# A change to a kernel

A Trainium2 kernel in Tile for eight cores. Each change is traced through the code before it is run; then its result is given, and at the end why.

## The inputs

From the reference program:

~~~python
kernel_name = 'mk_flamingo_gated_d1_seqx_r8_e5e71d'
~~~

The reference program's inputs, by name, type and shape, before any split over the cores:

~~~text
x: bfloat16 [32, 128, 128]
ctx_2048: bfloat16 [32, 128, 256]
mask_BxS2_fk1: bfloat16 [32, 128]
g_xattn: bfloat16 [1]
g_ffn: bfloat16 [1]
L0_xattn_W_src: bfloat16 [256, 256]
L0_xattn_b_src: bfloat16 [256]
L0_xattn_W_tgt: bfloat16 [128, 128]
L0_xattn_b_tgt: bfloat16 [128]
L0_xattn_W_out: bfloat16 [128, 256]
L0_xattn_b_out: bfloat16 [128]
L0_ffn_router_w: bfloat16 [8, 128]
L0_ffn_w1: bfloat16 [8, 128, 512]
L0_ffn_w2: bfloat16 [8, 512, 128]
~~~

## The kernel

This version passes the check below.

~~~python
import concourse.bass as bass
from concourse import mybir
BF = mybir.dt.bfloat16
F32 = mybir.dt.float32
I32 = mybir.dt.int32
AF = mybir.ActivationFunctionType
OP = mybir.AluOpType
AX = mybir.AxisListType
ALL = ("core_a", "core_b", "hbm")
NEG = -30000.0
NB = 4
def input_shard_spec():
    return {
        "x": (ALL, None, None),
        "ctx_2048": (ALL, None, None),
        "mask_BxS2_fk1": (ALL, None),
    }
def kernel(tc, ins, outs):
    nc = tc.nc
    out = outs[0][:, :, :]
    ins = {k: (v[:] if len(v.shape) == 1 else v[tuple(slice(None) for _ in v.shape)]) for k, v in ins.items()}
    with (
        tc.manual_schedule(),
        tc.sbuf_pool(name="const", bufs=1) as cp,
        tc.sbuf_pool(name="work", bufs=2) as wp,
        tc.psum_pool(name="ps", bufs=2) as pp,
    ):
        body(tc, nc, out, ins, cp, wp, pp)
def body(tc, nc, out, ins, cp, wp, pp):
    mm = nc.tensor.matmul
    tr = nc.tensor.transpose
    def sm(dt=F32):
        return pp.tile([128, 512 if dt == F32 else 1024], dt, name="sm", bufs=4)
    def big():
        return pp.tile([128, 8, 128], F32, name="big", bufs=2)
    x_sb = [cp.tile([128, 2, 128], BF, name=f"x_sb{g}") for g in range(2)]
    ctx_sb = cp.tile([128, NB, 256], BF, name="ctx_sb")
    ws_sb = cp.tile([128, 2, 256], BF, name="ws_sb")
    wt_sb = cp.tile([128, 128], BF, name="wt_sb")
    wo_sb = cp.tile([128, 256], BF, name="wo_sb")
    rowsA = cp.tile([128, 128], BF, name="rowsA")
    rowsK = cp.tile([128, 128], BF, name="rowsK")
    rowsB = cp.tile([128, 128], BF, name="rowsB")
    dum = cp.tile([128, 512], BF, name="dum")
    ident = cp.tile([128, 128], BF, name="ident")
    hm8 = cp.tile([128, 8], BF, name="hm8")
    hmf = cp.tile([128, 8, 128], BF, name="hmf")
    ones = cp.tile([128, 128], BF, name="ones")
    epsc = cp.tile([128, 1], F32, name="epsc")
    mhalf = cp.tile([128, 2], F32, name="mhalf")
    w1_sb = [cp.tile([128, 2, 512], BF, name=f"w1_{i}") for i in range(4)]
    w2_sb = [cp.tile([128, 2, 4, 128], BF, name=f"w2_{i}") for i in range(4)]
    wsb = cp.tile([128, 512], BF, name="wsb")
    wtT = cp.tile([128, 128], BF, name="wtT")
    cT = cp.tile([128, 2, NB, 128], BF, name="cT")
    colA = cp.tile([128, 8], F32, name="colA")
    colK = cp.tile([128, 2], F32, name="colK")
    tmb = cp.tile([128, NB * 128], BF, name="tmb")
    mbias = cp.tile([128, NB], F32, name="mbias")
    KT = cp.tile([128, NB, 128], BF, name="KT")
    V = cp.tile([128, NB, 8, 17], BF, name="V")
    xnT = [cp.tile([128, 256], BF, name=f"xnT{g}") for g in range(2)]
    QT = [cp.tile([128, 256], BF, name=f"QT{g}") for g in range(2)]
    qe = [cp.tile([128, 8, 128], BF, name=f"qe{b}") for b in range(NB)]
    rwT = cp.tile([128, 8], BF, name="rwT")
    gt = cp.tile([128, 2], F32, name="gt")
    rowsG = cp.tile([128, 128], BF, name="rowsG")
    woG = cp.tile([128, 256], BF, name="woG")
    x2nT = [cp.tile([128, 256], BF, name=f"x2nT{g}") for g in range(2)]
    acc = [cp.tile([128, 2, 128], F32, name=f"acc{g}") for g in range(2)]
    cw = [cp.tile([128, 2, 8], F32, name=f"cw{g}") for g in range(2)]
    bad = cp.tile([128, 32], BF, name="bad")
    mine = [cp.tile([128, 260], BF, name="mine0"), cp.tile([128, 256], BF, name="mine1")]
    every = [cp.tile([128, 8, 260], BF, name="every0"), cp.tile([128, 8, 256], BF, name="every1")]
    unsafe = cp.tile([1, 1], I32, name="unsafe")
    nc.scalar.preload_act_table_set("natural_log_exp_and_others")
    nc.vector.memset(rowsA[:], 0.0)
    nc.vector.memset(rowsK[:], 0.0)
    nc.vector.memset(rowsB[:], 0.0)
    nc.vector.memset(dum[:], 0.0)
    nc.vector.memset(epsc[:], 1e-5)
    nc.vector.memset(mhalf[:], -0.5)
    nc.vector.memset(ones[:], 1.0)
    def load_x(g):
        nc.sync.dma_start(
            out=x_sb[g][:], in_=ins["x"][2 * g:2 * g + 2].rearrange("b (q i) d -> (b q) i d", i=2)
        )
    load_x(0)
    nc.sync.dma_start(out=ctx_sb[:], in_=ins["ctx_2048"].rearrange("b s f -> s b f"))
    nc.sync.dma_start(out=ws_sb[:], in_=ins["L0_xattn_W_src"].rearrange("(k o) f -> o k f", o=128))
    nc.sync.dma_start(out=rowsA[0:4, :], in_=ins["mask_BxS2_fk1"])
    nc.sync.dma_start(out=wt_sb[:], in_=ins["L0_xattn_W_tgt"])
    nc.sync.dma_start(out=rowsA[4:5, :], in_=ins["L0_xattn_b_tgt"].unsqueeze(0))
    nc.sync.dma_start(out=rowsK[0:2, :], in_=ins["L0_xattn_b_src"].rearrange("(k p) -> k p", p=128))
    load_x(1)
    nc.sync.dma_start(out=wo_sb[:], in_=ins["L0_xattn_W_out"])
    nc.sync.dma_start(out=rowsB[9:10, 0:1], in_=ins["g_xattn"].unsqueeze(0))
    nc.sync.dma_start(out=rowsB[9:10, 1:2], in_=ins["g_ffn"].unsqueeze(0))
    nc.sync.dma_start(out=rowsB[0:1, :], in_=ins["L0_xattn_b_out"].unsqueeze(0))
    nc.sync.dma_start(out=rowsB[1:9, :], in_=ins["L0_ffn_router_w"])
    for i in range(4):
        es = slice(2 * i, 2 * i + 2)
        nc.sync.dma_start(out=w1_sb[i][:], in_=ins["L0_ffn_w1"][es].rearrange("e d h -> d e h"))
        nc.sync.dma_start(out=w2_sb[i][:], in_=ins["L0_ffn_w2"][es].rearrange("e (p c) d -> p e c d", c=4))
    nc.gpsimd.memset(ident[:], 0.0)
    nc.gpsimd.affine_select(
        out=ident[:], in_=ident[:], compare_op=OP.not_equal, fill=1.0, base=0,
        pattern=[[-1, 128]], channel_multiplier=1,
    )
    nc.gpsimd.memset(hm8[:], 0.25)
    nc.gpsimd.affine_select(
        out=hm8[:], in_=hm8[:], compare_op=OP.is_ge, fill=0.0, base=0,
        pattern=[[-16, 8]], channel_multiplier=1,
    )
    nc.gpsimd.affine_select(
        out=hm8[:], in_=hm8[:], compare_op=OP.is_ge, fill=0.0, base=15,
        pattern=[[16, 8]], channel_multiplier=-1,
    )
    nc.gpsimd.memset(V[:, :, :, 16], 1.0)
    nc.gpsimd.memset(mine[0][:], 0.0)
    nc.scalar.copy(hmf[:], hm8[:].unsqueeze(2).broadcast_to([128, 8, 128]))
    def filler(n, t=None, w=512):
        t = t or sm()
        for _ in range(n):
            mm(t[:, 0:w], dum[:, 0:128], dum[:, 0:w], start=True, stop=True)
    pd = big()
    filler(5, pd[:].rearrange("p h t -> p (h t)"))
    def stats(src, mv):
        st = wp.tile([128, 6], F32, name="st", bufs=4)
        nc.vector.bn_stats(st[:], src)
        nc.vector.bn_aggr(mv, st[:])
    def rstd_act(mv):
        ln = wp.tile([128, 2], F32, name="ln")
        nc.scalar.activation(ln[:], mv[:, :, 1], AF.Ln, bias=epsc[:])
        rs = wp.tile([128, 2], F32, name="rs")
        nc.scalar.activation(rs[:], ln[:], AF.Exp, scale=-0.5)
        return rs
    def rstd_pool(mv):
        ve = wp.tile([128, 2], F32, name="ve")
        nc.vector.tensor_scalar_add(ve[:], mv[:, :, 1], 1e-5)
        rs = wp.tile([128, 2], F32, name="rs")
        nc.gpsimd.tensor_tensor(rs[:], ve[:], mhalf[:], op=OP.pow)
        return rs
    def ln1(g):
        mv = wp.tile([128, 2, 2], F32, name="mv")
        for i in range(2):
            stats(x_sb[g][:, i, :], mv[:, i, :])
        rs = rstd_act(mv)
        xn = wp.tile([128, 2, 128], BF, name="xn")
        for i in range(2):
            nc.vector.tensor_scalar(
                xn[:, i, :], x_sb[g][:, i, :], mv[:, i, 0:1], rs[:, i:i + 1], op0=OP.subtract, op1=OP.mult
            )
        return xn
    def ln1_T(g, xn):
        px = sm(BF)
        for i in range(2):
            tr(px[:, i * 128:(i + 1) * 128], xn[:, i, :], ident[:])
        nc.vector.tensor_copy(
            xnT[g][:].rearrange("d (p i) -> d i p", i=2), px[:, 0:256].rearrange("d (i p) -> d i p", i=2)
        )
    def q_proj(g):
        pq = sm()
        mm(pq[:, 0:256], wtT[:], xnT[g][:], start=True, stop=True)
        return pq
    def q_evac(g, pq, i):
        r = slice(i * 128, (i + 1) * 128)
        nc.vector.scalar_tensor_tensor(
            QT[g][:, r], pq[:, r], colA[:, 4:5], tmb[:, g * 256 + i * 128:g * 256 + (i + 1) * 128],
            op0=OP.add, op1=OP.mult,
        )
    def q_expand(b, eng):
        g, i = divmod(b, 2)
        eng.tensor_tensor(
            qe[b][:], QT[g][:, i * 128:(i + 1) * 128].unsqueeze(1).broadcast_to([128, 8, 128]), hmf[:], op=OP.mult
        )
    def wsT(j, k):
        o = (j * 2 + k) * 128
        return wsb[:, o:o + 128]
    pc = sm(BF)
    xn0 = ln1(0)
    for j in range(2):
        for b in range(NB):
            o = (j * 4 + b) * 128
            tr(pc[:, o:o + 128], ctx_sb[:, b, j * 128:(j + 1) * 128], ident[:])
    nc.scalar.copy(cT[:, 0].rearrange("p b s -> p (b s)"), pc[:, 0:512])
    pw = sm(BF)
    for j in range(2):
        for k in range(2):
            o = (j * 2 + k) * 128
            tr(pw[:, o:o + 128], ws_sb[:, k, j * 128:(j + 1) * 128], ident[:])
    nc.scalar.copy(wsb[:], pw[:, 0:512])
    ln1_T(0, xn0)
    tr(pw[:, 512:640], wt_sb[:], ident[:])
    nc.vector.tensor_copy(wtT[:], pw[:, 512:640])
    nc.vector.tensor_copy(cT[:, 1].rearrange("p b s -> p (b s)"), pc[:, 512:1024])
    pcol = sm(BF)
    tr(pcol[:, 0:128], rowsA[:], ident[:])
    nc.vector.tensor_copy(colA[:, 0:5], pcol[:, 0:5])
    nc.vector.tensor_scalar(mbias[:], colA[:, 0:4], 0.0, NEG, op0=OP.is_equal, op1=OP.mult)
    pm = sm()
    for b in range(NB):
        mm(pm[:, b * 128:(b + 1) * 128], ident[:, b:b + 1].broadcast_to([128, 128]), rowsA[:], start=True, stop=True)
    nc.scalar.copy(tmb[:], pm[:])
    pq = q_proj(0)
    tr(pcol[:, 128:256], rowsK[:], ident[:])
    nc.vector.tensor_copy(colK[:], pcol[:, 128:130])
    q_evac(0, pq, 0)
    q_expand(0, nc.vector)
    q_evac(0, pq, 1)
    kv = big()
    for j in range(2):
        mm(kv[:, 0:4, :], wsT(j, 0), cT[:, j].rearrange("p b s -> p (b s)"), start=(j == 0), stop=(j == 1))
    nc.scalar.activation(KT[:], kv[:, 0:4, :], AF.Identity, bias=colK[:, 0:1])
    for b in range(NB):
        for j in range(2):
            mm(kv[:, 4 + b, :], cT[:, j, b, :], wsT(j, 1), start=(j == 0), stop=(j == 1))
    nc.scalar.copy(V[:, :, :, 0:16], kv[:, 4:8, :].rearrange("p b (h d) -> p b h d", h=8))
    def scores(b, nmT=None, selr=None):
        ST = big()
        for g in range(2):
            gs = slice(g * 4, g * 4 + 4)
            mm(ST[:, gs, :], KT[:, b, :], qe[b][:, gs, :], start=True, stop=nmT is None)
            if nmT is not None:
                for h in range(g * 4, g * 4 + 4):
                    mm(ST[:, h, :], selr[:, h, :], nmT[:], start=False, stop=(h % 4 == 3))
        return ST
    def probs(b, ST):
        P = wp.tile([128, 8, 128], BF, name="P", bufs=3)
        nc.scalar.activation(P[:], ST[:], AF.Exp, bias=mbias[:, b:b + 1])
        return P
    def weighted(b, P, pu):
        o = (b % 2) * 136
        for h in range(8):
            mm(pu[:, o + h * 17:o + h * 17 + 17], P[:, h, :], V[:, b, h, :], start=True, stop=True)
    def normalise(b, pu):
        o = (b % 2) * 136
        u3 = pu[:, o:o + 136].rearrange("p (h d) -> p h d", d=17)
        rd = wp.tile([128, 8], F32, name="rd")
        nc.vector.reciprocal(rd[:], u3[:, :, 16])
        un = wp.tile([128, 8, 16], BF, name="un")
        nc.vector.tensor_tensor(
            un[:], u3[:, :, 0:16], rd[:].unsqueeze(2).broadcast_to([128, 8, 16]), op=OP.mult
        )
        return un
    def guard(g, pu):
        u3 = pu[:, 0:272].rearrange("p (h d) -> p h d", d=17)
        cl = wp.tile([128, 16], F32, name="cl")
        nc.vector.tensor_scalar(cl[:], u3[:, :, 16], 1e30, 1e-30, op0=OP.min, op1=OP.max)
        nc.vector.tensor_tensor(bad[:, g * 16:g * 16 + 16], cl[:], u3[:, :, 16], op=OP.not_equal)
    def u_T(b, un, pt, uT):
        i = b % 2
        tr(pt[:, i * 128:(i + 1) * 128], un[:].rearrange("p h d -> p (h d)"), ident[:])
        nc.vector.tensor_scalar_add(uT[:, i * 128:(i + 1) * 128], pt[:, i * 128:(i + 1) * 128], colK[:, 1:2])
    def resid(g):
        pa = sm()
        mm(pa[:, 0:256], ident[:], x_sb[g][:].rearrange("p i d -> p (i d)"), start=True, stop=False)
        mm(
            pa[:, 0:256], ident[:, 0:1].broadcast_to([128, 128]),
            rowsG[:].unsqueeze(1).broadcast_to([128, 2, 128]), start=False, stop=False,
        )
        for i in range(2):
            mm(pa[:, i * 128:i * 128 + 128], xnT[g][:, i::2], woG[:, 0:128], start=False, stop=False)
        return pa
    def project(g, pa, uT):
        for i in range(2):
            r = slice(i * 128, i * 128 + 128)
            mm(pa[:, r], uT[:, i::2], woG[:, 128:256], start=False, stop=(i == 1))
    def ln2(g, pa, rstd):
        mv = wp.tile([128, 2, 2], F32, name="mv2")
        for i in range(2):
            stats(pa[:, i * 128:i * 128 + 128], mv[:, i, :])
        rs = rstd(mv)
        nc.scalar.copy(acc[g][:].rearrange("p i d -> p (i d)"), pa[:, 0:256])
        x2n = wp.tile([128, 2, 128], BF, name="x2n")
        for i in range(2):
            nc.vector.tensor_scalar(
                x2n[:, i, :], pa[:, i * 128:i * 128 + 128], mv[:, i, 0:1], rs[:, i:i + 1],
                op0=OP.subtract, op1=OP.mult,
            )
        return x2n
    def x2_T(g, x2n):
        pt2 = sm(BF)
        for i in range(2):
            tr(pt2[:, i * 128:(i + 1) * 128], x2n[:, i, :], ident[:])
        nc.vector.tensor_copy(x2nT[g][:], pt2[:, 0:256])
    def logits(g):
        pl = sm()
        for i in range(2):
            mm(pl[:, i * 8:i * 8 + 8], x2nT[g][:, i * 128:i * 128 + 128], rwT[:], start=True, stop=True)
        return pl
    def router(g, pl):
        lg = wp.tile([128, 2, 8], F32, name="lg")
        nc.vector.tensor_copy(lg[:].rearrange("p b e -> p (b e)"), pl[:, 0:16])
        m8 = wp.tile([128, 2, 8], F32, name="m8")
        dl = wp.tile([128, 2, 8], F32, name="dl")
        mr = wp.tile([128, 2, 8], F32, name="mr")
        for i in range(2):
            nc.vector.max(m8[:, i, :], lg[:, i, :])
        nc.vector.tensor_tensor(dl[:], lg[:], m8[:, :, 0:1].broadcast_to([128, 2, 8]), op=OP.subtract)
        th = wp.tile([128, 2, 8], F32, name="th")
        nc.scalar.activation(th[:], dl[:], AF.Tanh, scale=0.5)
        nc.vector.memset(m8[:, :, 2:8], 3.0e38)
        for i in range(2):
            nc.vector.match_replace(mr[:, i, :], m8[:, i, :], lg[:, i, :], -3.0e38)
        sel = wp.tile([128, 2, 8], F32, name="sel")
        nc.vector.tensor_tensor(sel[:], mr[:], lg[:], op=OP.not_equal)
        den = wp.tile([128, 2, 8], F32, name="den")
        nc.vector.tensor_scalar(den[:], th[:], -1.0, 1.0, op0=OP.mult, op1=OP.add)
        nc.vector.reciprocal(den[:], den[:])
        ex = wp.tile([128, 2, 8], F32, name="ex")
        nc.vector.scalar_tensor_tensor(ex[:], th[:], 1.0, den[:], op0=OP.add, op1=OP.mult)
        es = wp.tile([128, 2, 8], F32, name="es")
        nc.vector.tensor_tensor(es[:], ex[:], sel[:], op=OP.mult)
        s1 = wp.tile([128, 2, 2], F32, name="s1")
        nc.vector.tensor_reduce(s1[:, 0, :], ex[:], axis=AX.X, op=OP.add)
        nc.vector.tensor_reduce(s1[:, 1, :], es[:], axis=AX.X, op=OP.add)
        s2 = wp.tile([128, 2], F32, name="s2")
        nc.vector.scalar_tensor_tensor(s2[:], s1[:, 0, :], 1e-9, s1[:, 1, :], op0=OP.mult, op1=OP.add)
        nc.vector.reciprocal(s2[:], s2[:])
        nc.vector.scalar_tensor_tensor(
            cw[g][:], es[:], gt[:, 1:2], s2[:].unsqueeze(2).broadcast_to([128, 2, 8]), op0=OP.mult, op1=OP.mult
        )
    def mm1(g, e):
        hp = big()
        hp4 = hp[:].rearrange("p (c i) t -> p c (i t)", c=4)
        for c in range(4):
            mm(hp4[:, c, :], w1_sb[e // 2][:, e % 2, c::4], x2nT[g][:], start=True, stop=True)
        hs = wp.tile([128, 4, 256], BF, name="hs", bufs=3)
        nc.scalar.activation(hs[:], hp4, AF.Gelu)
        return hs
    def mm2(g, e, hs):
        yp = sm()
        for i in range(2):
            for c in range(4):
                mm(
                    yp[:, i * 128:i * 128 + 128], hs[:, c, i * 128:i * 128 + 128], w2_sb[e // 2][:, e % 2, c, :],
                    start=(c == 0), stop=(c == 3),
                )
        return yp
    def combine(g, e, yp):
        for i in range(2):
            dst = mine[g][:, i * 128:i * 128 + 128] if e == 7 else acc[g][:, i, :]
            nc.vector.scalar_tensor_tensor(
                dst, yp[:, i * 128:i * 128 + 128], cw[g][:, i, e:e + 1], acc[g][:, i, :], op0=OP.mult, op1=OP.add
            )
    out_v = out.rearrange("(r g b) (q i) d -> g (b q) r (i d)", g=2, b=2, i=2)
    def send(g, dst):
        with tc.collective(replica_groups=[list(range(8))], shared_outs=[dst[:]], sems=1) as cc:
            (recv,) = cc.sems
            inc = cc.remote_dma_broadcast_einops(dst[:], mine[g][:], remote_sem=recv, repeat="R p f -> S p R f")
            cc.wait_inc(recv, inc, acquire=[dst[:]])
    def store(g, src):
        nc.sync.dma_start(out=out_v[g], in_=src[:, :, 0:256])
    xn1 = ln1(1)
    ST0 = scores(0)
    q_expand(1, nc.vector)
    P0 = probs(0, ST0)
    ln1_T(1, xn1)
    ST1 = scores(1)
    pq1 = q_proj(1)
    P1 = probs(1, ST1)
    q_evac(1, pq1, 0)
    q_evac(1, pq1, 1)
    q_expand(2, nc.vector)
    q_expand(3, nc.gpsimd)
    pg = sm()
    mm(pg[:, 0:2], ident[:, 9:10].broadcast_to([128, 128]), rowsB[:, 0:2], start=True, stop=True)
    puA = sm()
    weighted(0, P0, puA)
    nc.scalar.activation(gt[:], pg[:, 0:2], AF.Exp, scale=2.0)
    nc.vector.tensor_scalar_add(gt[:], gt[:], 1.0)
    nc.vector.reciprocal(gt[:], gt[:])
    nc.vector.tensor_scalar(gt[:], gt[:], -2.0, 1.0, op0=OP.mult, op1=OP.add)
    nc.vector.tensor_scalar_mul(rowsG[:], rowsB[:], gt[:, 0:1])
    un0 = normalise(0, puA)
    ptA = sm(BF)
    for j in range(2):
        tr(ptA[:, 256 + j * 128:384 + j * 128], wo_sb[:, j * 128:(j + 1) * 128], ident[:])
    tr(ptA[:, 512:640], rowsB[:], ident[:])
    nc.vector.tensor_scalar_mul(woG[:], ptA[:, 256:512], gt[:, 0:1])
    nc.vector.tensor_copy(rwT[:], ptA[:, 513:521])
    uTA = wp.tile([128, 256], BF, name="uT")
    u_T(0, un0, ptA, uTA)
    ST2 = scores(2)
    P2 = probs(2, ST2)
    weighted(1, P1, puA)
    paA = resid(0)
    un1 = normalise(1, puA)
    u_T(1, un1, ptA, uTA)
    project(0, paA, uTA)
    ST3 = scores(3)
    P3 = probs(3, ST3)
    puB = sm()
    weighted(2, P2, puB)
    x2nA = ln2(0, paA, rstd_act)
    guard(0, puA)
    un2 = normalise(2, puB)
    ptB = sm(BF)
    uTB = wp.tile([128, 256], BF, name="uT")
    u_T(2, un2, ptB, uTB)
    weighted(3, P3, puB)
    paB = resid(1)
    x2_T(0, x2nA)
    plA = logits(0)
    hsA = [mm1(0, 0), mm1(0, 1)]
    un3 = normalise(3, puB)
    u_T(3, un3, ptB, uTB)
    project(1, paB, uTB)
    ypA = [mm2(0, 0, hsA[0])]
    guard(1, puB)
    x2nB = ln2(1, paB, rstd_pool)
    nc.vector.tensor_reduce(mine[0][:, 258:259], bad[:], axis=AX.X, op=OP.max)
    router(0, plA)
    hsA.append(mm1(0, 2))
    x2_T(1, x2nB)
    combine(0, 0, ypA[0])
    plB = None
    prev = (0, 1)
    steps = [(g, e) for g in range(2) for e in range(8)]
    hs = {(0, 1): hsA[1], (0, 2): hsA[2]}
    for n in range(1, 16):
        g, e = steps[n]
        yp = mm2(g, e, hs.pop((g, e)))
        if n + 2 < 16:
            hs[steps[n + 2]] = mm1(*steps[n + 2])
        combine(g, e, yp)
        if n == 2:
            plB = logits(1)
            router(1, plB)
        if n == 7:
            send(0, every[0])
            store(0, every[0])
        if n == 10:
            fl = wp.tile([128, 8], BF, name="fl")
            nc.vector.tensor_copy(fl[:], every[0][:, :, 258])
            pf = sm()
            mm(pf[:, 0:8], ones[:], fl[:], start=True, stop=True)
            nbad = cp.tile([1, 1], F32, name="nbad")
            nc.vector.tensor_reduce(nbad[:], pf[0:1, 0:8], axis=AX.X, op=OP.add)
            nc.vector.tensor_copy(unsafe[:], nbad[:])
    send(1, every[1])
    store(1, every[1])
~~~

## The check

Each version is built for the chip and then run in the instruction-level simulator with its race detector on. The run must end, and the outputs must be finite and agree with the reference within bounds. A version can fail by a data race, a semaphore race, a deadlock, NaN or inf, wrong values, a read of memory that it has not written, or a refusal by the build. The simulator fills memory that was never written with NaN and refuses most reads of bytes that still belong to an earlier tile. Tile gives a tile its slot at its first write; tiles of one tag take their slots in the order in which the code first writes them, while other ready work may be reordered; a deadlock over slots is found when the kernel is built.

## Change 1, to the kernel above

~~~diff
--- before.py
+++ after.py
@@ -33,7 +33,8 @@
         return pp.tile([128, 512 if dt == F32 else 1024], dt, name="sm", bufs=4)
     def big():
         return pp.tile([128, 8, 128], F32, name="big", bufs=2)
-    x_sb = [cp.tile([128, 2, 128], BF, name=f"x_sb{g}") for g in range(2)]
+    x_all = cp.tile([128, 2, 2, 128], BF, name="x_all")
+    x_sb = [x_all[:, g] for g in range(2)]
     ctx_sb = cp.tile([128, NB, 256], BF, name="ctx_sb")
     ws_sb = cp.tile([128, 2, 256], BF, name="ws_sb")
     wt_sb = cp.tile([128, 128], BF, name="wt_sb")
@@ -81,18 +82,16 @@
     nc.vector.memset(epsc[:], 1e-5)
     nc.vector.memset(mhalf[:], -0.5)
     nc.vector.memset(ones[:], 1.0)
-    def load_x(g):
-        nc.sync.dma_start(
-            out=x_sb[g][:], in_=ins["x"][2 * g:2 * g + 2].rearrange("b (q i) d -> (b q) i d", i=2)
-        )
-    load_x(0)
+    nc.sync.dma_start(
+        out=x_all[:].rearrange("p g i d -> p g (i d)"),
+        in_=ins["x"].rearrange("(g b) (q i) d -> (b q) g (i d)", g=2, i=2),
+    )
     nc.sync.dma_start(out=ctx_sb[:], in_=ins["ctx_2048"].rearrange("b s f -> s b f"))
     nc.sync.dma_start(out=ws_sb[:], in_=ins["L0_xattn_W_src"].rearrange("(k o) f -> o k f", o=128))
     nc.sync.dma_start(out=rowsA[0:4, :], in_=ins["mask_BxS2_fk1"])
     nc.sync.dma_start(out=wt_sb[:], in_=ins["L0_xattn_W_tgt"])
     nc.sync.dma_start(out=rowsA[4:5, :], in_=ins["L0_xattn_b_tgt"].unsqueeze(0))
     nc.sync.dma_start(out=rowsK[0:2, :], in_=ins["L0_xattn_b_src"].rearrange("(k p) -> k p", p=128))
-    load_x(1)
     nc.sync.dma_start(out=wo_sb[:], in_=ins["L0_xattn_W_out"])
     nc.sync.dma_start(out=rowsB[9:10, 0:1], in_=ins["g_xattn"].unsqueeze(0))
     nc.sync.dma_start(out=rowsB[9:10, 1:2], in_=ins["g_ffn"].unsqueeze(0))
@@ -142,20 +141,18 @@
         nc.gpsimd.tensor_tensor(rs[:], ve[:], mhalf[:], op=OP.pow)
         return rs
     def ln1(g):
-        mv = wp.tile([128, 2, 2], F32, name="mv")
-        for i in range(2):
-            stats(x_sb[g][:, i, :], mv[:, i, :])
-        rs = rstd_act(mv)
         xn = wp.tile([128, 2, 128], BF, name="xn")
         for i in range(2):
             nc.vector.tensor_scalar(
-                xn[:, i, :], x_sb[g][:, i, :], mv[:, i, 0:1], rs[:, i:i + 1], op0=OP.subtract, op1=OP.mult
+                xn[:, i, :], x_sb[g][:, i, :], mvs[g][:, i, 0:1], rss[g][:, i:i + 1], op0=OP.subtract, op1=OP.mult
             )
         return xn
     def ln1_T(g, xn):
         px = sm(BF)
         for i in range(2):
             tr(px[:, i * 128:(i + 1) * 128], xn[:, i, :], ident[:])
+        return px
+    def ln1_copy(g, px):
         nc.vector.tensor_copy(
             xnT[g][:].rearrange("d (p i) -> d i p", i=2), px[:, 0:256].rearrange("d (i p) -> d i p", i=2)
         )
@@ -177,45 +174,55 @@
     def wsT(j, k):
         o = (j * 2 + k) * 128
         return wsb[:, o:o + 128]
-    pc = sm(BF)
-    xn0 = ln1(0)
+    mvs = [wp.tile([128, 2, 2], F32, name=f"mv_{g}") for g in range(2)]
+    for g in range(2):
+        for i in range(2):
+            stats(x_sb[g][:, i, :], mvs[g][:, i, :])
+    rss = [rstd_act(mvs[g]) for g in range(2)]
+    pc = pp.tile([128, 2, 1024], BF, name="big", bufs=2)
     for j in range(2):
         for b in range(NB):
-            o = (j * 4 + b) * 128
-            tr(pc[:, o:o + 128], ctx_sb[:, b, j * 128:(j + 1) * 128], ident[:])
-    nc.scalar.copy(cT[:, 0].rearrange("p b s -> p (b s)"), pc[:, 0:512])
+            tr(pc[:, j, b * 128:(b + 1) * 128], ctx_sb[:, b, j * 128:(j + 1) * 128], ident[:])
+        nc.scalar.copy(cT[:, j].rearrange("p b s -> p (b s)"), pc[:, j, 0:512])
+    xn0 = ln1(0)
     pw = sm(BF)
     for j in range(2):
         for k in range(2):
             o = (j * 2 + k) * 128
             tr(pw[:, o:o + 128], ws_sb[:, k, j * 128:(j + 1) * 128], ident[:])
-    nc.scalar.copy(wsb[:], pw[:, 0:512])
-    ln1_T(0, xn0)
-    tr(pw[:, 512:640], wt_sb[:], ident[:])
-    nc.vector.tensor_copy(wtT[:], pw[:, 512:640])
-    nc.vector.tensor_copy(cT[:, 1].rearrange("p b s -> p (b s)"), pc[:, 512:1024])
+    px0 = ln1_T(0, xn0)
+    nc.vector.tensor_copy(wsb[:], pw[:, 0:512])
     pcol = sm(BF)
+    tr(pcol[:, 256:384], wt_sb[:], ident[:])
     tr(pcol[:, 0:128], rowsA[:], ident[:])
-    nc.vector.tensor_copy(colA[:, 0:5], pcol[:, 0:5])
-    nc.vector.tensor_scalar(mbias[:], colA[:, 0:4], 0.0, NEG, op0=OP.is_equal, op1=OP.mult)
+    ln1_copy(0, px0)
+    nc.vector.tensor_copy(wtT[:], pcol[:, 256:384])
     pm = sm()
     for b in range(NB):
         mm(pm[:, b * 128:(b + 1) * 128], ident[:, b:b + 1].broadcast_to([128, 128]), rowsA[:], start=True, stop=True)
     nc.scalar.copy(tmb[:], pm[:])
-    pq = q_proj(0)
-    tr(pcol[:, 128:256], rowsK[:], ident[:])
-    nc.vector.tensor_copy(colK[:], pcol[:, 128:130])
-    q_evac(0, pq, 0)
-    q_expand(0, nc.vector)
-    q_evac(0, pq, 1)
+    nc.vector.tensor_copy(colA[:, 0:5], pcol[:, 0:5])
     kv = big()
     for j in range(2):
         mm(kv[:, 0:4, :], wsT(j, 0), cT[:, j].rearrange("p b s -> p (b s)"), start=(j == 0), stop=(j == 1))
-    nc.scalar.activation(KT[:], kv[:, 0:4, :], AF.Identity, bias=colK[:, 0:1])
+    pq = q_proj(0)
+    pk = sm(BF)
+    tr(pk[:, 0:128], rowsK[:], ident[:])
+    nc.vector.tensor_copy(colK[:], pk[:, 0:2])
+    for g in range(2):
+        nc.scalar.activation(
+            KT[:, 2 * g:2 * g + 2, :], kv[:, 2 * g:2 * g + 2, :], AF.Identity, bias=colK[:, 0:1]
+        )
+    q_evac(0, pq, 0)
+    q_expand(0, nc.vector)
     for b in range(NB):
         for j in range(2):
             mm(kv[:, 4 + b, :], cT[:, j, b, :], wsT(j, 1), start=(j == 0), stop=(j == 1))
     nc.scalar.copy(V[:, :, :, 0:16], kv[:, 4:8, :].rearrange("p b (h d) -> p b h d", h=8))
+    q_evac(0, pq, 1)
+    q_expand(1, nc.vector)
+    nc.vector.tensor_scalar(mbias[:], colA[:, 0:4], 0.0, NEG, op0=OP.is_equal, op1=OP.mult)
+    xn1 = ln1(1)
     def scores(b, nmT=None, selr=None):
         ST = big()
         for g in range(2):
@@ -254,7 +261,7 @@
         nc.vector.tensor_scalar_add(uT[:, i * 128:(i + 1) * 128], pt[:, i * 128:(i + 1) * 128], colK[:, 1:2])
     def resid(g):
         pa = sm()
-        mm(pa[:, 0:256], ident[:], x_sb[g][:].rearrange("p i d -> p (i d)"), start=True, stop=False)
+        mm(pa[:, 0:256], ident[:], x_sb[g].rearrange("p i d -> p (i d)"), start=True, stop=False)
         mm(
             pa[:, 0:256], ident[:, 0:1].broadcast_to([128, 128]),
             rowsG[:].unsqueeze(1).broadcast_to([128, 2, 128]), start=False, stop=False,
@@ -352,49 +359,47 @@
             cc.wait_inc(recv, inc, acquire=[dst[:]])
     def store(g, src):
         nc.sync.dma_start(out=out_v[g], in_=src[:, :, 0:256])
-    xn1 = ln1(1)
     ST0 = scores(0)
-    q_expand(1, nc.vector)
     P0 = probs(0, ST0)
-    ln1_T(1, xn1)
+    px1 = ln1_T(1, xn1)
+    ln1_copy(1, px1)
     ST1 = scores(1)
     pq1 = q_proj(1)
     P1 = probs(1, ST1)
     q_evac(1, pq1, 0)
+    q_expand(2, nc.vector)
     q_evac(1, pq1, 1)
-    q_expand(2, nc.vector)
-    q_expand(3, nc.gpsimd)
+    q_expand(3, nc.vector)
     pg = sm()
     mm(pg[:, 0:2], ident[:, 9:10].broadcast_to([128, 128]), rowsB[:, 0:2], start=True, stop=True)
-    puA = sm()
-    weighted(0, P0, puA)
     nc.scalar.activation(gt[:], pg[:, 0:2], AF.Exp, scale=2.0)
-    nc.vector.tensor_scalar_add(gt[:], gt[:], 1.0)
-    nc.vector.reciprocal(gt[:], gt[:])
-    nc.vector.tensor_scalar(gt[:], gt[:], -2.0, 1.0, op0=OP.mult, op1=OP.add)
-    nc.vector.tensor_scalar_mul(rowsG[:], rowsB[:], gt[:, 0:1])
-    un0 = normalise(0, puA)
     ptA = sm(BF)
     for j in range(2):
         tr(ptA[:, 256 + j * 128:384 + j * 128], wo_sb[:, j * 128:(j + 1) * 128], ident[:])
     tr(ptA[:, 512:640], rowsB[:], ident[:])
+    puA = sm()
+    weighted(0, P0, puA)
+    ST2 = scores(2)
+    P2 = probs(2, ST2)
+    un0 = normalise(0, puA)
+    nc.vector.tensor_scalar_add(gt[:], gt[:], 1.0)
+    nc.vector.reciprocal(gt[:], gt[:])
+    nc.vector.tensor_scalar(gt[:], gt[:], -2.0, 1.0, op0=OP.mult, op1=OP.add)
     nc.vector.tensor_scalar_mul(woG[:], ptA[:, 256:512], gt[:, 0:1])
+    nc.gpsimd.tensor_scalar_mul(rowsG[:], rowsB[:], gt[:, 0:1])
     nc.vector.tensor_copy(rwT[:], ptA[:, 513:521])
     uTA = wp.tile([128, 256], BF, name="uT")
+    weighted(1, P1, puA)
+    ST3 = scores(3)
+    P3 = probs(3, ST3)
     u_T(0, un0, ptA, uTA)
-    ST2 = scores(2)
-    P2 = probs(2, ST2)
-    weighted(1, P1, puA)
     paA = resid(0)
     un1 = normalise(1, puA)
     u_T(1, un1, ptA, uTA)
     project(0, paA, uTA)
-    ST3 = scores(3)
-    P3 = probs(3, ST3)
     puB = sm()
     weighted(2, P2, puB)
     x2nA = ln2(0, paA, rstd_act)
-    guard(0, puA)
     un2 = normalise(2, puB)
     ptB = sm(BF)
     uTB = wp.tile([128, 256], BF, name="uT")
@@ -402,6 +407,7 @@
     weighted(3, P3, puB)
     paB = resid(1)
     x2_T(0, x2nA)
+    guard(0, puA)
     plA = logits(0)
     hsA = [mm1(0, 0), mm1(0, 1)]
     un3 = normalise(3, puB)
~~~

### Trace

1. Hunks in diff order.
 - `x_all` [128,2,2,128] BF replaces two x tiles; `x_sb[g]` becomes a view of it.
 - One DMA replaces `load_x(0)` and `load_x(1)`.
 - `ln1` uses `mvs`/`rss` computed earlier (tags `mv_0`, `mv_1`, `rs`); `ln1_T` is split, with the copy in `ln1_copy`.
 - `pc` moves from tag `sm` to tag `big` as [128,2,1024] BF.
 - `wsb` is copied on Vector, `wt` is transposed into `pcol`, and `rowsK` goes into a new `sm` tile `pk`.
 - The `KT` activation is split in two; `q_evac`, `q_expand`, `mbias` and `ln1(1)` move.
 - `resid` drops a `[:]`.
 - `ptA`, `puA`, `ST2`, `ST3` and the gate work are reordered; `rowsG` moves to GpSimd.
 - `guard(0, puA)` moves from before `ptB` to after `x2_T(0, x2nA)`.

2. Does the single x DMA place the same rows? Source `(g b) (q i) d -> (b q) g (i d)`: partition b·64+q, group g, then 256 elements. The old load took rows `2*g:2*g+2` as `(b q) i d`. The mapping is identical, and `b` and `q` merge into one stride of 256 elements. The destination has dim 0 over 128 partitions. All x bytes are written before `stats` reads `x_sb[g][:, i, :]`.

3. Is `pc` legal in `big`? 2·1024·2 B = 4096 B, equal to 8·128·4 B. Each `j` starts on a 2 KiB boundary, so transposes and copies of j=0 and j=1 sit in separate banks. Transposes write 128 adjacent bf16 elements from even offsets, which the Trainium skill's PSUM page gives as the case where each element lands at its own address. `big` order is `pd`, `pc`, `kv`, `ST0`, `ST1`: `kv` follows the end of `pd`, and `ST0` follows the two `cT` copies. This closes.

4. SBUF tags. `rs` has two buffers: `rss[0]` and `rss[1]` are both live, and the next `rs` comes in `ln2(0)`, after `ln1(0)` and `ln1(1)`. `xn` has two buffers for `xn0` and `xn1`. `P` has three: `P3` needs `P0` to end, and `weighted(0, P0, puA)` precedes `P3`. `un2` needs `un0`, whose transpose in `u_T(0, un0, ...)` is written earlier. None blocks.

5. Who writes the moved reads? `colK` comes from `pk[:, 0:2]` before `KT`. `colA` and `tmb` are written before `q_evac(0, pq, 0)`. `mbias` is written before `probs(0, ST0)`. `rowsG` is written by GpSimd from SBUF `rowsB` and `gt` before `resid(0)`, with no PSUM operand. `rwT` and `woG` come before their matmuls. `bad` is complete after `guard(1, puB)`, before `tensor_reduce(mine[0][:, 258:259], bad[:])`. Values hold.

6. KT split: `kv[:, 0:4, :]` is one 512-column bank, closed by `stop=(j == 1)` before either activation. The V matmuls use heads 4 to 7, the second bank, so their `first_mm` clears nothing still accumulating in the first bank.

7. Early `sm` slots (four buffers): `pw`, `px0`, `pcol`, `pm` fill them. `pq` can take `pw`'s slot, since the `wsb` copy is written earlier. `pk` can take `px0`'s after `ln1_copy(0, px0)`. `px1` follows the `colA` and `wtT` copies; `pq1` follows `tmb`; `pg` follows `q_evac(0, pq, 1)`; `ptA` follows the `colK` copy; `puA` follows `ln1_copy(1, px1)`; `paA` follows `q_evac(1, pq1, 1)`; `puB` follows the `gt` Exp. All have their release written before the next first write.

8. Middle `sm` slots. At `u_T(2, un2, ptB, uTB)`, `puA` is not finished, because `guard(0, puA)` still has to read it. `puB` is live. `ptA` ended with `u_T(1, ...)`, and `paA` ends with `ln2(0)`. So `ptB` gets `ptA`'s slot and `paB = resid(1)` gets `paA`'s. Now live: `puA`, `puB`, `ptB`, `paB`. Four of four.

9. The next first write is `pt2 = sm(BF)` in `x2_T(0, x2nA)`. Which of the four has ended by then in written order?
 - `puB`: `normalise(3, puB)` and `guard(1, puB)` come later.
 - `ptB`: `u_T(3, un3, ptB, uTB)` comes later.
 - `paB`: `project(1, paB, uTB)` and `ln2(1, ...)` come later.
 - `puA`: `guard(0, puA)` is the line directly after `x2_T`.
 No slot is free. Previously the guard preceded `ptB`, so `puA` had ended and only three were live here.

10. Can the guard run first? Its inputs are ready once `weighted(1, P1, puA)` ends, and it depends on nothing in `x2_T`. A scheduler that moves ready Vector work ahead would issue it and free `puA`. In written order on Vector, however, `nc.vector.tensor_copy(x2nT[g][:], pt2[:, 0:256])` stands ahead of the guard's `tensor_scalar`. That copy waits for the PE transposes, which wait for `puA`'s slot, which waits for the guard behind the copy. The Trainium skill's PSUM page says VectorE's queue is strict FIFO, so once emitted that way it cannot be undone.

11. Which order applies? The kernel enters `tc.manual_schedule()`, and its hand interleaving suggests the written order is meant to be the issue order. The printed lines do not define that call. The passing code does fit written order: its tightest point, `ypA`, has `puB`, `paB`, `plA` and itself live, exactly four. It therefore never shows that reordering rescues a fifth live tile.

12. The rest of the tail: `plA` would reuse `pt2`'s slot after its copy, and `ypA` takes `ptB`'s after `u_T(3)`. The collective and the loop are unchanged. No other fault was found.

13. Weighing: values, banks and operands hold. The one serious place is the fifth live `sm` tile at `x2_T(0, x2nA)`, released only by the `guard(0, puA)` written after it on the same engine. If written order holds, the build should find a slot deadlock; if the ready guard may be lifted, the version would pass. The hand-ordered schedule tips the forecast to deadlock, with real doubt.

Verdict before the run: it deadlocks (chance of passing: 37 in 100).

### Result

The version deadlocked.

~~~text
concourse.bass_interp.DeadlockException: Deadlock detected!
Tile sm_414 (needed by I-415, InstMatmult from kernel.py::292) is waiting for a slot of tag 'sm' (without tag= or offset=, a tile's tag is its name) of pool 'ps' (bufs=4); all of that tag's slots are held by sm_316, sm_369, sm_397, sm_409.
If the tiles on a line above must be live at the same time, raise bufs= for their tag or give some of them another tag.
Core 0, ins I-416, InstMatmult from kernel.py::292 deadlocked waiting for instruction I-415, InstMatmult from kernel.py::292 to start in instruction I-416
Core 0, ins I-417, InstTensorCopy from kernel.py::293 deadlocked waiting for instruction I-416, InstMatmult from kernel.py::292 to complete in instruction I-417
Core 0, ins I-417, InstTensorCopy from kernel.py::293 deadlocked waiting for instruction I-415, InstMatmult from kernel.py::292 to complete in instruction I-417
Core 0, ins I-419, InstTensorScalarPtr from kernel.py::256 deadlocked waiting for instruction I-417, InstTensorCopy from kernel.py::293 to start in instruction I-419
Core 0, ins I-420, InstTensorTensor from kernel.py::257 deadlocked waiting for instruction I-419, InstTensorScalarPtr from kernel.py::256 to complete in instruction I-420
Core 0, ins I-422, InstMatmult from kernel.py::297 deadlocked waiting for instruction I-417, InstTensorCopy from kernel.py::293 to complete in instruction I-422
Core 0, ins I-422, InstMatmult from kernel.py::297 deadlocked waiting for instruction I-415, InstMatmult from kernel.py::292 to start in instruction I-422
Core 0, ins I-422, InstMatmult from kernel.py::297 deadlocked waiting for instruction I-416, InstMatmult from kernel.py::292 to start in instruction I-422
Core 0, ins I-423, InstMatmult from kernel.py::297 deadlocked waiting for instruction I-417, InstTensorCopy from kernel.py::293 to complete in instruction I-423
Core 0, ins I-423, InstMatmult from kernel.py::297 deadlocked waiting for instruction I-415, InstMatmult
~~~

## Why change 1 failed

Another version passed the same check. Against the failing version:

~~~diff
--- before.py
+++ after.py
@@ -273,11 +273,13 @@
         for i in range(2):
             r = slice(i * 128, i * 128 + 128)
             mm(pa[:, r], uT[:, i::2], woG[:, 128:256], start=False, stop=(i == 1))
-    def ln2(g, pa, rstd):
+    def ln2(g, pa, rstd, pu):
         mv = wp.tile([128, 2, 2], F32, name="mv2")
         for i in range(2):
             stats(pa[:, i * 128:i * 128 + 128], mv[:, i, :])
         rs = rstd(mv)
+        if pu is not None:
+            guard(g, pu)
         nc.scalar.copy(acc[g][:].rearrange("p i d -> p (i d)"), pa[:, 0:256])
         x2n = wp.tile([128, 2, 128], BF, name="x2n")
         for i in range(2):
@@ -399,7 +401,7 @@
     project(0, paA, uTA)
     puB = sm()
     weighted(2, P2, puB)
-    x2nA = ln2(0, paA, rstd_act)
+    x2nA = ln2(0, paA, rstd_act, puA)
     un2 = normalise(2, puB)
     ptB = sm(BF)
     uTB = wp.tile([128, 256], BF, name="uT")
@@ -407,15 +409,13 @@
     weighted(3, P3, puB)
     paB = resid(1)
     x2_T(0, x2nA)
-    guard(0, puA)
     plA = logits(0)
     hsA = [mm1(0, 0), mm1(0, 1)]
     un3 = normalise(3, puB)
     u_T(3, un3, ptB, uTB)
     project(1, paB, uTB)
     ypA = [mm2(0, 0, hsA[0])]
-    guard(1, puB)
-    x2nB = ln2(1, paB, rstd_pool)
+    x2nB = ln2(1, paB, rstd_pool, puB)
     nc.vector.tensor_reduce(mine[0][:, 258:259], bad[:], axis=AX.X, op=OP.max)
     router(0, plA)
     hsA.append(mm1(0, 2))
~~~

The tag `sm` has `bufs=4`, and `x2_T(0, x2nA)` needs a fifth live tile. When `pt2` is first written, these are held:
- `puA`, until `guard(0, puA)`;
- `puB`, until `normalise(3, puB)` and `guard(1, puB)`;
- `ptB`, until `u_T(3, un3, ptB, uTB)`;
- `paB`, until `project(1, paB, uTB)` and `ln2(1, ...)`.

They are likely sm_316, sm_369, sm_397 and sm_409; the message does not map ids to names. Sm_414 fits `pt2`: its two transposes are I-415 and I-416, and the `x2nT` copy is I-417.

The change wrote `guard(0, puA)` directly after `x2_T(0, x2nA)`. The guard's first instruction, I-419, waits for I-417 to start. I-417 waits for I-415 and I-416, and I-415 waits for a slot. Only the guard, last reader of `puA`, could free that one, so the wait closes on itself. The deciding rule comes from the message: the guard is held behind I-417 in written order although its inputs are ready.

The first kernel also had `x2_T` there, but its guard stood before `ptB = sm(BF)`, leaving three tiles live. The repair puts `guard(g, pu)` inside `ln2`, passes `puA` at the call and deletes the late guard. `puA` then ends before `pt2`; this cures the cycle.

On a chip. The build stops while the instructions are being ordered, so no program exists and nothing reaches a chip.

The trace in hindsight. The forecast was right, with the real cause. Step 9 decided it: it named the four holders and the guard written one line too late, and the message lists four held slots of `sm`. One label is false, without effect on the forecast: step 6 says that the V matmuls use heads 4 to 7, but `kv[:, 4 + b, :]` holds one block for each batch row `b`; the second bank it names is right. 

Steps 10 and 11 left open whether the ready guard may be lifted above the copy; step 11 says of `tc.manual_schedule()` that "The printed lines do not define that call", so the choice there was a guess. I-419 waiting for I-417 to start settles it: the guard was not lifted.

Recounted, step 11's four at `ypA` holds (`puB`, `paB`, `plA`, `ypA`), but it is not the only tightest point: the passing kernel also reaches four at `pt2` (`puB`, `ptB`, `paB`, `pt2`) and at `plA` (`puB`, `ptB`, `paB`, `plA`). No second fault was named.

To carry over. When a hand-ordered kernel moves a PSUM tile's last read later, recount the live tiles of its tag at each first write it now follows; here, under `tc.manual_schedule()`, a ready reader written after the blocked work on its engine did not come forward to free the slot.
